# A change to a kernel

A Trainium2 kernel in Tile for eight cores. Each change is traced through the code before it is run; then its result is given, and at the end why.

## The inputs

From the reference program:

~~~python
kernel_name = 'mk_audio_tower_d1_tok_audfeat512_r4_853c15'
~~~

The reference program's inputs, by name, type and shape, before any split over the cores:

~~~text
x: bfloat16 [8, 64, 1000]
L0_tok_W1: bfloat16 [202, 808]
L0_tok_b1: bfloat16 [808]
L0_tok_W2: bfloat16 [808, 128]
L0_tok_b2: bfloat16 [128]
L0_attn_A: bfloat16 [32, 32]
L0_attn_B: bfloat16 [32, 128]
L0_attn_C: bfloat16 [128, 32]
L0_attn_D: bfloat16 [128]
L0_attn_log_dt: bfloat16 [128]
L0_attn_W_out: bfloat16 [128, 128]
L0_attn_b_out: bfloat16 [128]
L0_ffn_Wuz: bfloat16 [256, 128]
L0_ffn_buz: bfloat16 [256]
L0_ffn_Wwz: bfloat16 [256, 256]
L0_ffn_bwz: bfloat16 [256]
L0_ffn_Wur: bfloat16 [256, 128]
L0_ffn_bur: bfloat16 [256]
L0_ffn_Wwr: bfloat16 [256, 256]
L0_ffn_bwr: bfloat16 [256]
L0_ffn_Wu: bfloat16 [256, 128]
L0_ffn_bu: bfloat16 [256]
L0_ffn_Ww: bfloat16 [256, 256]
L0_ffn_bw: bfloat16 [256]
L0_ffn_Wo: bfloat16 [128, 256]
L0_ffn_bo: bfloat16 [128]
~~~

## The kernel

This version passes the check below.

~~~python
import numpy as np
import ml_dtypes
import concourse.bass as bass
import concourse.tile as tile
from concourse import mybir
DT = mybir.dt
AF = mybir.ActivationFunctionType
OP = mybir.AluOpType
ET = mybir.EngineType
F32, F16, BF = DT.float32, DT.float16, DT.bfloat16
L = 320
CHUNKS = [(0, 16), (16, 32), (32, 64), (64, 128), (128, 192), (192, 256), (256, 320)]
NDBL = 19
PI = float(np.pi)
def input_shard_spec():
    return {"x": (("core_a", "core_b", "hbm"), None, None)}
def _dft_table():
    n = np.arange(200)[:, None].astype(np.float64)
    k = np.arange(101)[None, :].astype(np.float64)
    ph = 2 * np.pi * ((n * k) % 200) / 200
    c, s = np.cos(ph), -np.sin(ph)
    s[:, 0] = 0.0
    s[:, 100] = 0.0
    out = np.zeros((128, 2, 2, 2, 101), ml_dtypes.bfloat16)
    for i, m in enumerate((c, s)):
        hi = m.astype(ml_dtypes.bfloat16)
        lo = (m - hi.astype(np.float64)).astype(ml_dtypes.bfloat16)
        for j, w in enumerate((hi, lo)):
            out[:, 0, j, i] = w[:128]
            out[:72, 1, j, i] = w[128:]
    ident = np.eye(128, dtype=ml_dtypes.bfloat16)
    return np.concatenate([ident, out.reshape(128, -1)], axis=1)
def kernel(tc, ins, outs):
    nc = tc.nc
    from contextlib import ExitStack
    with ExitStack() as es:
        sb = es.enter_context(tc.sbuf_pool(name="sb", bufs=1))
        def T(shape, dt, name):
            return sb.tile(shape, dt, name=name)
        mm = nc.tensor.matmul
        V, A_, G = nc.vector, nc.scalar, nc.gpsimd
        table = nc.inline_tensor(_dft_table(), name="dfttab")
        tab = T([128, 128 + 808], BF, "tab")
        x_sb = T([128, 3, 256], BF, "x_sb")
        xr = ins["x"][:, :, :].flatten().rearrange("(t p) -> t p", p=200)
        ld = T([128, 128], BF, "ld")
        a_bf = T([32, 32], BF, "a_bf")
        b_bf = T([32, 128], BF, "b_bf")
        c_bf = T([128, 32], BF, "c_bf")
        d_bf = T([128, 1], BF, "d_bf")
        w1a = T([102, 808], BF, "w1a")
        w1b = T([101, 808], BF, "w1b")
        w2 = T([101, 8, 128], BF, "w2")
        b2bc = T([128, 128], BF, "b2bc")
        bobc = T([128, 128], BF, "bobc")
        wout = T([128, 128], BF, "wout")
        wn = {k: T([128, 2, 256], BF, "wn" + k) for k in "rzc"}
        un = {k: T([128, 2, 128], BF, "un" + k) for k in "rzc"}
        won = T([128, 256], BF, "won")
        biasL = T([128, 3, 256], BF, "biasL")
        boP = T([128, 128], BF, "boP")
        ab16, an16 = T([102, L], F16, "ab16"), T([101, L], F16, "an16")
        ones = T([128, 128], BF, "ones")
        nhalf = T([128, 1], F32, "nhalf")
        tiny = T([128, 1], F32, "tiny")
        G.memset(nhalf[:], -0.5)
        G.memset(tiny[:], 1e-30)
        V.memset(x_sb[:, :, 200:256], 0.0)
        V.memset(ab16[96:102, :], 1.0 / 32)
        V.memset(boP[:], 0.0)
        V.memset(biasL[:], 0.0)
        V.memset(ones[:], 1.0)
        suf = {"r": "r", "z": "z", "c": ""}
        sp, ac = nc.sync, nc.scalar
        sp.dma_start(out=ld[:], in_=ins["L0_attn_log_dt"][:].partition_broadcast(128))
        ac.dma_start(out=tab[:, 0:128], in_=table[:, 0:128])
        nc.gpsimd.dma_start(out=tab[:, 128:], in_=table[:, 128:])
        sp.dma_start(out=a_bf[:], in_=ins["L0_attn_A"][:, :])
        sp.dma_start(out=x_sb[:, 0, 0:200], in_=xr[0:128, :])
        sp.dma_start(out=x_sb[:96, 1:3, 0:200], in_=xr[128:L, :].rearrange("(j p) c -> p j c", p=96))
        sp.dma_start(out=w1b[:], in_=ins["L0_tok_W1"][101:202, :])
        sp.dma_start(out=w1a[0:101, :], in_=ins["L0_tok_W1"][0:101, :])
        sp.dma_start(out=w1a[101:102, :], in_=ins["L0_tok_b1"][:].unsqueeze(0))
        sp.dma_start(out=w2[:], in_=ins["L0_tok_W2"][:, :].rearrange("(c p) d -> p c d", p=101))
        sp.dma_start(out=b2bc[:], in_=ins["L0_tok_b2"][:].partition_broadcast(128))
        sp.dma_start(out=b_bf[:], in_=ins["L0_attn_B"][:, :])
        sp.dma_start(out=wout[:], in_=ins["L0_attn_W_out"][:, :])
        sp.dma_start(out=c_bf[:], in_=ins["L0_attn_C"][:, :])
        sp.dma_start(out=d_bf[:], in_=ins["L0_attn_D"][:].unsqueeze(1))
        sp.dma_start(out=bobc[:], in_=ins["L0_attn_b_out"][:].partition_broadcast(128))
        for k in "rzc":
            sp.dma_start(out=wn[k][:], in_=ins["L0_ffn_Ww" + suf[k]][:, :].rearrange("(h p) d -> p h d", p=128))
            sp.dma_start(out=un[k][:], in_=ins["L0_ffn_Wu" + suf[k]][:, :].rearrange("(h p) d -> p h d", p=128))
        for i, k in enumerate("rzc"):
            sp.dma_start(out=biasL[0:1, i, :], in_=ins["L0_ffn_bu" + suf[k]][:].unsqueeze(0))
            sp.dma_start(out=biasL[1:2, i, :], in_=ins["L0_ffn_bw" + suf[k]][:].unsqueeze(0))
        sp.dma_start(out=won[:], in_=ins["L0_ffn_Wo"][:, :])
        sp.dma_start(out=boP[0:1, :], in_=ins["L0_ffn_bo"][:].unsqueeze(0))
        idb = tab[:, 0:128]
        dft = tab[:, 128:].rearrange("p (k j i f) -> p k j i f", k=2, j=2, i=2)
        id16 = T([128, 128], F16, "id16")
        id32 = T([32, 32], F32, "id32")
        I2 = T([32, 32], F32, "I2")
        pk = es.enter_context(tc.psum_pool(name="pk", bufs=1))
        U = pk.tile([128, 512], F32, name="U")
        X = pk.tile([128, 512], F32, name="X")
        pro = ExitStack()
        pp = pro.enter_context(tc.psum_pool(name="pp", bufs=1))
        pR, pP, pRE, pIM, pH0, pH1 = [pp.tile([128, 512], F32, name="q" + n) for n in ("R", "P", "RE", "IM", "H0", "H1")]
        plan = []
        def op(eng, dur, fn, r, w, pr, rel=0.0):
            plan.append((eng, dur, fn, tuple(r.split()), tuple(w.split()), pr, rel))
        e, dts, mh = T([128, 128], F32, "e"), T([128, 1], F32, "dts"), T([128, 2], F32, "mh")
        M, Msq, Mq, MqT, Xm, XT, Zm, invT = [T([32, 32], F32, n) for n in ("M", "Msq", "Mq", "MqT", "Xm", "XT", "Zm", "invT")]
        ss, Dr = T([32, 1], F32, "ss"), T([32, 1], F32, "Dr")
        Rm = [T([32, 32], F32, f"Rm{i}") for i in range(3)]
        Pm = [T([32, 32], F32, f"Pm{i}") for i in range(2)]
        AbT, BbT = T([128, 128], F16, "AbT"), T([128, 128], F16, "BbT")
        b32 = T([32, 128], F32, "b32")
        qR, qP = pR[:32, 0:32], pP[:32, 0:32]
        AX = mybir.AxisListType.X
        V.memset(AbT[:], 0.0)
        V.memset(BbT[:], 0.0)
        def vop(dur, fn, r, w, pr=0, rel=0.0):
            op("DVE", dur, fn, r, w, pr, rel)
        def pop(dur, fn, r, w, pr=0, rel=0.0):
            op("PE", dur, fn, r, w, pr, rel)
        def aop(dur, fn, r, w, pr=0, rel=0.0):
            op("ACT", dur, fn, r, w, pr, rel)
        def gop(dur, fn, r, w, pr=0, rel=0.0):
            op("POOL", dur, fn, r, w, pr, rel)
        gop(0.23, lambda: G.tensor_copy(id16[:], idb), "", "id16", 3, 12.0)
        gop(0.23, lambda: G.tensor_copy(b32[:], b_bf[:]), "", "b32", 3, 16.0)
        aop(0.1, lambda: A_.preload_act_table_set("natural_log_exp_and_others"), "", "tbl", 0, 9.5)
        aop(0.2, lambda: A_.activation(e[:], ld[:], AF.Exp), "tbl", "e", 0, 10.9)
        vop(0.085, lambda: V.tensor_copy(id32[:], tab[:32, 0:32]), "", "id32", 0, 11.4)
        vop(0.135, lambda: V.tensor_scalar(e[:], e[:], 1e-4, 1.0, op0=OP.max, op1=OP.min), "e", "e")
        vop(0.2, lambda: V.reduce_sum(dts[:], e[:], axis=AX), "e", "dts")
        vop(0.07, lambda: V.tensor_scalar(mh[:, 0:1], dts[:], -0.5 / 128, None, op0=OP.mult), "dts", "mh0")
        vop(0.163, lambda: V.scalar_tensor_tensor(M[:], a_bf[:], mh[:32, 0:1], id32[:], op0=OP.mult, op1=OP.add), "mh0 id32", "M")
        vop(0.1, lambda: V.tensor_tensor(Msq[:], M[:], M[:], op=OP.mult), "M", "Msq")
        vop(0.1, lambda: V.reduce_sum(ss[:], Msq[:], axis=AX), "Msq", "ss")
        gop(0.505, lambda: G.tensor_tensor(Dr[:], ss[:], nhalf[:32, :], op=OP.pow), "ss", "Dr")
        vop(0.07, lambda: V.tensor_scalar(mh[:, 1:2], dts[:], 1.0 / 128, None, op0=OP.mult), "dts", "mh1", 3)
        vop(0.085, lambda: V.tensor_scalar(I2[:], id32[:], 2.0, None, op0=OP.mult), "id32", "I2", 3)
        vop(0.146, lambda: V.tensor_scalar(Mq[:], M[:], Dr[:, 0:1], None, op0=OP.mult), "M Dr", "Mq")
        vop(0.1, lambda: V.transpose(MqT[:], Mq[:]), "Mq", "MqT")
        pop(0.107, lambda: mm(qR, MqT[:], MqT[:], start=True, stop=True), "MqT", "qR")
        vop(0.1, lambda: V.scalar_tensor_tensor(Rm[0][:], qR, -1.0 / 32, id32[:], op0=OP.mult, op1=OP.add), "qR id32", "R0")
        vop(0.1, lambda: V.tensor_tensor(Pm[0][:], Rm[0][:], id32[:], op=OP.add), "R0 id32", "P0")
        def upd(k):
            b = (k + 1) % 3
            pop(0.107, lambda: mm(qP, Rm[b][:], Pm[k % 2][:], start=True, stop=True), f"R{b} P{k % 2}", "qP")
            vop(0.102, lambda: V.tensor_tensor(Pm[1 - k % 2][:], qP, Pm[k % 2][:], op=OP.add), f"qP P{k % 2}", f"P{1 - k % 2}")
        def dbl(k):
            a, b = k % 3, (k + 1) % 3
            pop(0.107, lambda: mm(qR, Rm[a][:], Rm[a][:], start=True, stop=True), f"R{a}", "qR")
            if k > 0:
                upd(k - 1)
            vop(0.098, lambda: V.tensor_copy(Rm[b][:], qR), "qR", f"R{b}")
        for k in range(NDBL):
            dbl(k)
        upd(NDBL - 1)
        P = Pm[NDBL % 2]
        pn = f"P{NDBL % 2}"
        pB = pR[:, 64:96]
        pop(0.107, lambda: mm(qR, Mq[:], P[:], start=True, stop=True), "Mq " + pn, "qR")
        pop(0.107, lambda: mm(qP, P[:], Mq[:], start=True, stop=True), "Mq " + pn, "qP")
        vop(0.098, lambda: V.tensor_scalar(Xm[:], qR, 1.0 / 32, None, op0=OP.mult), "qR", "Xm")
        vop(0.098, lambda: V.tensor_scalar(XT[:], qP, 1.0 / 32, None, op0=OP.mult), "qP", "XT")
        pop(0.107, lambda: mm(qR, MqT[:], Xm[:], start=True, stop=True), "MqT Xm", "qR")
        vop(0.102, lambda: V.tensor_tensor(Zm[:], I2[:], qR, op=OP.subtract), "I2 qR", "Zm")
        pop(0.107, lambda: mm(qP, Zm[:], XT[:], start=True, stop=True), "Zm XT", "qP")
        vop(0.158, lambda: V.tensor_scalar(invT[:], qP, Dr[:, 0:1], None, op0=OP.mult), "qP Dr", "invT")
        pop(0.107, lambda: mm(pB, b32[:], invT[:], start=True, stop=True), "b32 invT", "qR")
        vop(0.102, lambda: V.scalar_tensor_tensor(AbT[:32, 0:32], invT[:], 2.0, id32[:], op0=OP.mult, op1=OP.subtract), "invT id32", "AbT")
        vop(0.158, lambda: V.tensor_scalar(BbT[:, 0:32], pB, mh[:, 1:2], None, op0=OP.mult), "qR mh1", "BbT")
        xT = T([128, 2, 384], BF, "xT")
        xb = X[:, :].bitcast(BF)
        ub = U[:, :].bitcast(BF)
        g16 = T([101, 8, L], F16, "g16")
        h = T([128, 3, 128], F32, "h")
        hb2 = T([128, 3, 128], F32, "hb2")
        x1 = T([128, 3, 128], F16, "x1")
        x1T = T([128, 384], F16, "x1T")
        nj = (128, 128, 64)
        def layernorm(dst, src, nm, eng=None):
            n = src.shape[0]
            p0 = src.base_partition() if callable(src.base_partition) else src.base_partition
            st = T([128, 6], F32, "st" + nm)
            ag = T([128, 2], F32, "ag" + nm)
            rs = T([128, 1], F32, "rs" + nm)
            ve = T([128, 1], F32, "ve" + nm)
            sl = slice(p0, p0 + n)
            ops = [
                lambda: V.bn_stats(st[sl, :], src),
                lambda: V.bn_aggr(ag[sl, :], st[sl, :]),
                lambda: V.tensor_scalar(ve[sl, :], ag[sl, 1:2], 1e-5, None, op0=OP.add),
                lambda: G.tensor_tensor(rs[sl, :], ve[sl, :], nhalf[sl, :], op=OP.pow),
                lambda: (eng or V).tensor_scalar(dst, src, ag[sl, 0:1], rs[sl, 0:1], op0=OP.subtract, op1=OP.mult),
            ]
            return ops
        slices = ((0, 128, (0,)), (128, L, (1, 2)))
        f = {}
        for q, (a, b, js) in enumerate(slices):
            for n in ("re2", "im2", "xa", "sx", "sy", "s", "r", "den", "rec", "ls", "w", "at", "iq", "m", "q0"):
                f[n, q] = T([101, b - a], F32, f"{n}_{q}")
        class Tok:
            def __init__(self, q):
                self.q = q
                self.a, self.b, self.js = slices[q]
                self.pr = 1
                self.n = self.b - self.a
                self.RE, self.IM = ((pRE, pIM), (pH0, pH1))[q][0][:101, 0:self.n], ((pRE, pIM), (pH0, pH1))[q][1][:101, 0:self.n]
            def F(self, nm):
                return f[nm, self.q][:]
            def N(self, names):
                if self.q:
                    names = names.replace("pRE", "pH0").replace("pIM", "pH1")
                return " ".join(x if x in ("pRE", "pIM", "pH0", "pH1", "X", "tbl") else f"{x}.{self.q}" for x in names.split())
            def go(self, kind, dur, fn, r, w, rel=0.0, pr=None):
                op(kind, dur, fn, self.N(r), self.N(w), self.pr if pr is None else max(pr, 0), rel)
            def front(self):
                q, a, b, js, F, RE, IM, go = self.q, self.a, self.b, self.js, self.F, self.RE, self.IM, self.go
                o, n, g, bk, bn = (0, 128, 128, xb, "X") if q == 0 else (0, 192, 96, ub, "U")
                def tr():
                    for i, j in enumerate(js):
                        for kh in range(2):
                            nc.tensor.transpose(bk[:, o + kh * n + i * g:o + kh * n + i * g + g], x_sb[:g, j, kh * 128:kh * 128 + 128], idb[:g, :g])
                def dftmm(dst, i, c):
                    kh, j = c // 2, c % 2
                    mm(dst, dft[:, kh, j, i, :], xT[:, kh, a:b], start=(c == 0), stop=(c == 3))
                op("PE", 0.214 * len(js), tr, "", bn, 0, (11.9, 12.3)[q])
                op("ACT", 0.05 + n * 2 / 1200, lambda: A_.activation(xT[:, :, a:a + n], bk[:, o:o + 2 * n].rearrange("p (k c) -> p k c", k=2), AF.Copy), bn, f"xT.{q}", 0)
                for c in range(4):
                    go("PE", self.n / 1200, lambda c=c: dftmm(RE, 0, c), "xT", "pRE", 12.6, pr=-1)
                for c in range(4):
                    go("PE", self.n / 1200, lambda c=c: dftmm(IM, 1, c), "xT", "pIM", pr=-1)
                d = 0.05 + self.n / 1200
                go("ACT", d, lambda: A_.activation(F("re2"), RE, AF.Square), "pRE", "re2")
                go("ACT", d, lambda: A_.activation(F("im2"), IM, AF.Square), "pIM", "im2")
                go("DVE", 0.065 + self.n / 960, lambda: V.tensor_tensor(F("s"), F("re2"), F("im2"), op=OP.add), "re2 im2", "s")
                go("ACT", d, lambda: A_.activation(F("xa"), RE, AF.Abs), "pRE", "xa")
            def root(self):
                F, go = self.F, self.go
                d, dv = 0.095 + self.n / 1200, 0.065 + self.n / 960
                go("ACT", d, lambda: A_.activation(F("ls"), F("s"), AF.Ln, bias=tiny[:101, 0:1]), "s tbl", "ls")
                go("ACT", d - 0.045, lambda: A_.activation(F("r"), F("ls"), AF.Exp, scale=0.5), "ls tbl", "r")
                go("DVE", dv, lambda: V.tensor_tensor(F("den"), F("r"), F("xa"), op=OP.add), "r xa", "den")
                go("ACT", d - 0.045, lambda: A_.activation(F("ls"), F("den"), AF.Ln), "den tbl", "ls")
                go("ACT", d - 0.045, lambda: A_.activation(F("rec"), F("ls"), AF.Exp, scale=-1.0), "ls tbl", "rec")
            def mid(self):
                q, a, b, F, RE, IM, go = self.q, self.a, self.b, self.F, self.RE, self.IM, self.go
                d, dv, dp = 0.145 + self.n / 1200, 0.065 + self.n / 960, (0.41, 0.546)[q]
                go("ACT", d, lambda: A_.activation(F("sx"), RE, AF.Sign, bias=tiny[:101, 0:1]), "pRE", "sx", pr=2)
                go("DVE", dv, lambda: V.tensor_tensor(F("iq"), IM, F("sx"), op=OP.mult), "pIM sx", "iq", pr=2)
                go("DVE", dv, lambda: V.tensor_tensor(F("w"), F("iq"), F("rec"), op=OP.mult), "iq rec", "w")
                go("ACT", d, lambda: A_.activation(F("sy"), IM, AF.Sign, bias=tiny[:101, 0:1]), "pIM", "sy", pr=2)
                go("POOL", dp, lambda: G.tensor_tensor(F("m"), F("sy"), F("sx"), op=OP.mult), "sx sy", "m", pr=2)
                go("POOL", dp, lambda: G.tensor_tensor(F("q0"), F("sy"), F("m"), op=OP.subtract), "sy m", "q0", pr=2)
                go("ACT", d - 0.05, lambda: A_.activation(ab16[0:101, a:b], F("r"), AF.Copy, scale=1.0 / 32), "r", "ab16", pr=1 + q)
            def arc(self):
                a, b, F, go = self.a, self.b, self.F, self.go
                d, dv = 0.095 + self.n / 1200, 0.065 + self.n / 960
                go("ACT", d, lambda: A_.activation(F("at"), F("w"), AF.Arctan), "w tbl", "at", pr=1 + self.q)
                go("DVE", dv, lambda: V.scalar_tensor_tensor(an16[:, a:b], F("q0"), PI / 4, F("at"), op0=OP.mult, op1=OP.add), "q0 at", "an16", pr=1 + self.q)
            def w1(self):
                q, a, b = self.q, self.a, self.b
                pr = (1, 4)[q]
                for m in range(8):
                    bi = m % 4
                    pm = (pRE, pIM, pH0, pH1)[bi][:101, 0:b - a]
                    bn = ("pRE", "pIM", "pH0", "pH1")[bi]
                    er = T([101, b - a], F32, f"er{q}{m}")
                    def mms(m=m, pm=pm):
                        mm(pm, w1a[:, m * 101:(m + 1) * 101], ab16[:, a:b], start=True, stop=False)
                        mm(pm, w1b[:, m * 101:(m + 1) * 101], an16[:, a:b], start=False, stop=True)
                    op("PE", self.n * 2 / 1200, mms, f"ab16.{q} an16.{q} w1b", bn, pr)
                    op("ACT", 0.05 + self.n / 1200, lambda pm=pm, er=er: A_.activation(er[:], pm, AF.Erf, scale=float(32 / np.sqrt(2))), bn + " tbl", f"er{m}.{q}", pr)
                    op("DVE", 0.065 + self.n / 960, lambda m=m, pm=pm, er=er: V.scalar_tensor_tensor(g16[:, m, a:b], er[:], 1.0, pm, op0=OP.add, op1=OP.mult), f"er{m}.{q} {bn}", f"g{m}.{q}", pr)
        def w2ln(j):
            n = nj[j]
            q = min(j, 1)
            pr = (1, 4, 4)[j]
            ph = (pH0, pH1, pRE)[j][:n, 384:512]
            bn = ("pH0", "pH1", "pRE")[j]
            tb = (U, X, X)[j][:, 448:512].bitcast(F16)
            tn = "UXX"[j]
            for m in range(8):
                op("PE", 0.107, lambda m=m: mm(ph, g16[:, m, j * 128:j * 128 + n], w2[:, m, :], start=(m == 0), stop=(m == 7)), f"g{m}.{q} {bn}", bn, pr, 18.0)
            ln = layernorm(x1[:n, j, :], h[:n, j, :], f"a{j}")
            op("DVE", 0.202, lambda: V.scalar_tensor_tensor(h[:n, j, :], ph, 16.0, b2bc[:n, :], op0=OP.mult, op1=OP.add), bn, f"h{j}", pr)
            op("DVE", 0.202, ln[0], f"h{j}", f"st{j}", pr)
            op("POOL", 0.383, lambda: G.tensor_tensor(hb2[:n, j, :], h[:n, j, :], bobc[:n, :], op=OP.add), f"h{j}", f"hb{j}", pr + 1)
            op("DVE", 0.075, ln[1], f"st{j}", f"ag{j}", pr)
            op("DVE", 0.069, ln[2], f"ag{j}", f"ve{j}", pr)
            op("POOL", 0.505, ln[3], f"ve{j}", f"rs{j}", pr)
            op("DVE", 0.256, ln[4], f"rs{j} ag{j} h{j}", f"x1{j}", pr)
            op("PE", 0.107, lambda: nc.tensor.transpose(tb[:, 0:n], x1[:n, j, :], id16[:n, :n]), f"x1{j} id16", tn, pr)
            op("ACT", 0.158, lambda: A_.activation(x1T[:, j * 128:j * 128 + n], tb[:, 0:n], AF.Copy), tn, f"xt{j}", pr)
        W = {k: T([128, 2, 256], BF, "W" + k) for k in "rzc"}
        UW = T([128, 3, 256], BF, "UW")
        WoT, wtT = T([128, 2, 128], BF, "WoT"), T([128, 128], BF, "wtT")
        WDT, WCT = T([128, 128], F16, "WDT"), T([128, 128], F16, "WCT")
        V.memset(WCT[:], 0.0)
        d32 = T([128, 1], F32, "d32")
        def wprep(k, rel):
            for ih in range(2):
                for oh in range(2):
                    op("PE", 0.107, lambda ih=ih, oh=oh: nc.tensor.transpose(xb[:, ih * 256 + oh * 128:ih * 256 + oh * 128 + 128], wn[k][:, oh, ih * 128:(ih + 1) * 128], idb), "", "X", 3, rel)
            for ih in range(2):
                op("ACT", 0.264, lambda ih=ih: A_.activation(W[k][:, ih, :], xb[:, ih * 256:(ih + 1) * 256], AF.Copy), "X", f"W{k}{ih}", 3)
        def uprep(rel):
            for i, k in enumerate("rzc"):
                for oh in range(2):
                    op("PE", 0.107, lambda i=i, k=k, oh=oh: nc.tensor.transpose(xb[:, i * 256 + oh * 128:i * 256 + oh * 128 + 128], un[k][:, oh, :], idb), "", "X", 3, rel)
            for i in range(3):
                op("ACT", 0.264, lambda i=i: A_.activation(UW[:, i, :], xb[:, i * 256:(i + 1) * 256], AF.Copy), "X", f"UW{i}", 3)
        def oprep(rel):
            for kh in range(2):
                op("PE", 0.107, lambda kh=kh: nc.tensor.transpose(xb[:, kh * 128:kh * 128 + 128], won[:, kh * 128:(kh + 1) * 128], idb), "", "X", 3, rel)
            op("PE", 0.107, lambda: nc.tensor.transpose(xb[:, 256:384], wout[:], idb), "", "X", 3, rel)
            op("ACT", 0.158, lambda: A_.activation(wtT[:], xb[:, 256:384], AF.Copy), "X", "wtT", 3)
            op("ACT", 0.264, lambda: A_.activation(WoT[:].rearrange("p a b -> p (a b)"), xb[:, 0:256], AF.Copy), "X", "WoT", 3)
            op("POOL", 0.124, lambda: G.tensor_copy(d32[:], d_bf[:]), "", "d32", 3, rel)
            op("PE", 0.107, lambda: mm(X[:32, 256:384], c_bf[:], wtT[:], start=True, stop=True), "wtT", "X", 3)
            op("POOL", 0.574, lambda: G.tensor_scalar(WDT[:], wtT[:], d32[:, 0:1], None, op0=OP.mult), "wtT d32", "WDT", 3)
            op("DVE", 0.198, lambda: V.tensor_copy(WCT[:32, :], X[:32, 256:384]), "X", "WCT", 3)
        def hb_mm(j):
            n = nj[j]
            mm(X[:n, 384:512], x1T[:, j * 128:j * 128 + n], WDT[:], start=True, stop=True)
        def hb_add(j):
            n = nj[j]
            V.tensor_tensor(hb2[:n, j, :], X[:n, 384:512], hb2[:n, j, :], op=OP.add)
        uB = lambda a, b: mm(U[:, a:b], BbT[:], x1T[:, a:b], start=(a == 0), stop=True, skip_group_check=True)
        t0, t1 = Tok(0), Tok(1)
        t0.front()
        t1.front()
        t0.root()
        t1.root()
        aop(1.283, lambda: A_.preload_act_table_set("sigmoid_and_others"), "", "tbl", 1)
        vop(0.279, lambda: V.tensor_scalar(w1b[:], w1b[:], 1.0 / 16, None, op0=OP.mult), "", "w1b", 1, 13.8)
        t0.mid()
        t1.mid()
        t0.arc()
        t0.w1()
        wprep("r", 20.0)
        wprep("z", 21.0)
        wprep("c", 22.2)
        oprep(24.5)
        uprep(23.5)
        w2ln(0)
        t1.arc()
        t1.w1()
        pop(0.107, lambda: uB(0, 128), "BbT xt0", "U")
        pop(0.107, lambda: hb_mm(0), "xt0 WDT", "X", 3)
        vop(0.202, lambda: hb_add(0), "X hb0", "hb0", 3)
        def emit_plan():
            n = len(plan)
            deps = [set() for _ in range(n)]
            lw, rd = {}, {}
            for i, (eng, dur, fn, r, w, pr, rel) in enumerate(plan):
                for x in r:
                    if x in lw:
                        deps[i].add((lw[x], 1))
                for x in w:
                    if x in lw:
                        deps[i].add((lw[x], 0))
                    for k in rd.get(x, ()):
                        if k != i:
                            deps[i].add((k, 0))
                for x in r:
                    rd.setdefault(x, []).append(i)
                for x in w:
                    lw[x] = i
                    rd[x] = []
            lat = {"PE": 0.197, "ACT": 0.165, "DVE": 0.145, "POOL": 0.2}
            end, free, order = {}, dict.fromkeys(lat, 0.0), []
            todo = list(range(n))
            while todo:
                cand = []
                for i in todo:
                    if all(d in end for d, _ in deps[i]):
                        eng, dur, fn, r, w, pr, rel = plan[i]
                        t = max([rel, free[eng]] + [end[d] + (0.0 if plan[d][0] == eng and (eng == "PE" or not raw) else lat[plan[d][0]] + (0.1 if pr else 0.0)) for d, raw in deps[i]])
                        cand.append((t, pr, i))
                t0, p0, i0 = min(cand)
                best = min((p, t, i) for t, p, i in cand if t <= t0 + 0.03 and plan[i][0] == plan[i0][0])
                p, t, i = best
                for t2, p2, i2 in cand:
                    if plan[i2][0] == plan[i][0] and p2 < p and p2 <= 1 and t2 < t + plan[i][1] - (0.1 if p2 == 0 else 0.2):
                        p, t, i = p2, t2, i2
                eng, dur = plan[i][0], plan[i][1]
                end[i] = free[eng] = t + dur
                order.append((t, len(order), i))
                todo.remove(i)
            for t, _, i in sorted(order):
                plan[i][2]()
        S = T([128, 384], F16, "S")
        zero = lambda x, d, w="": gop(d, lambda: G.memset(x, 0.0), "", w, 5, 15.0)
        zero(S[:], 0.35, "S")
        hist = T([128, L + 1, 4], F32, "hist")
        V.memset(hist[:, 0, :], 0.0)
        hv = lambda t: hist[:, t, :].rearrange("p (m i) -> p m i", i=2)[:, :, 1]
        hs16 = T([128, 2, 384], F16, "hs16")
        zero(hs16[:], 0.67)
        WS = T([128, 2, 256], F16, "WS")
        two = lambda n, dt: [T([128, 2], dt, n + str(i)) for i in range(2)]
        z, rh = two("z", F32), two("rh", F16)
        four = lambda n: [T([128, 2, 2], F32, n + str(i)) for i in range(2)]
        om, cv = four("om"), four("cv")
        for t in om:
            zero(t[:], 0.03)
        flat = lambda x: x[:].rearrange("p m i -> p (m i)")
        c16 = two("c16", F16)
        vp = [T([128, 2, 2], F16, f"vp{i}") for i in range(2)]
        h1 = T([128, 3, 128], F32, "h1")
        x2 = [T([128, 128], F16, f"x2_{i}") for i in range(2)]
        for t in x2:
            zero(t[:], 0.135)
        x2T = [T([128, 64], F16, f"x2T_{i}") for i in range(2)]
        o32 = T([128, 128], F32, "o32")
        mine = T([128, 3, 128], BF, "mine")
        zero(mine[:], 0.35)
        started = set()
        def wmm(bank, col, w, kh, m, rhs):
            mm(bank[m][:, col:col + 1], w[:, kh, m * 128:(m + 1) * 128], rhs, start=False, stop=True, skip_group_check=True)
        def ssm_mm(k):
            if 0 < k < L:
                mm(U[:, k:k + 1], AbT[:], S[:, k - 1:k], start=False, stop=True, skip_group_check=True)
        def ssm_act(k):
            if k < L:
                A_.activation(S[:, k:k + 1], U[:, k:k + 1], AF.Tanh)
        def bulk(ci, which):
            t0, t1 = CHUNKS[ci]
            for i, k in enumerate("rzc"):
                if k not in which:
                    continue
                for m in range(2):
                    bk = PB[k][m]
                    st = (k, m) not in started
                    started.add((k, m))
                    mm(bk[:, t0:t1], UW[:, i, m * 128:(m + 1) * 128], x2T[ci % 2][:, 0:t1 - t0], start=st, stop=False, skip_group_check=True)
                    mm(bk[:, t0:t1], biasL[:, i, m * 128:(m + 1) * 128], ones[:, 0:t1 - t0], start=False, stop=True, skip_group_check=True)
        def post(ci):
            t0, t1 = CHUNKS[ci]
            j = t0 // 128
            p1 = t1 - j * 128
            p0 = 0 if t1 <= 32 else t0 - j * 128
            sl = slice(p0, p1)
            hh = h1[sl, j, :]
            xx = x2[ci % 2]
            ln = layernorm(xx[sl, :], hh, f"b{ci}", G)
            off = t0 - j * 128
            def a_mm():
                mm(X[:, 0:128], S[:, j * 128:(j + 1) * 128], WCT[:], start=True, stop=True)
            def a_add():
                V.tensor_tensor(hh, X[sl, 0:128], hb2[sl, j, :], op=OP.add)
            def tr():
                mm(X[:, 0:t1 - t0], xx[:], id16[:, off:off + t1 - t0], start=True, stop=True)
            def cp():
                A_.activation(x2T[ci % 2][:, 0:t1 - t0], X[:, 0:t1 - t0], AF.Copy)
            return [
                [("pe", a_mm), ("dve", a_add)],
                [("dve", ln[0])],
                [("dve", ln[1])],
                [("dve", ln[2])],
                [("pool", ln[3]), ("pool", ln[4])],
                [("pe", tr)],
                [("act", cp), ("pe", lambda: bulk(ci, "r"))],
                [("pe0", lambda: bulk(ci, "c")), ("pe", lambda: bulk(ci, "z"))],
            ]
        def outp(t0, t1):
            j = t0 // 128
            sl = slice(t0 - j * 128, t1 - j * 128)
            def cv():
                A_.activation(hs16[:, :, t0:t1], hist[:, t0 + 1:t1 + 1, :].rearrange("p t (m i) -> p m t i", i=2)[:, :, :, 1], AF.Copy)
            def om_():
                for kh in range(2):
                    mm(X[:, 0:128], hs16[:, kh, j * 128:(j + 1) * 128], WoT[:, kh, :], start=(kh == 0), stop=False)
                mm(X[:, 0:128], ones[:], boP[:], start=False, stop=True)
            def sg():
                A_.activation(o32[sl, :], X[sl, 0:128], AF.Sigmoid)
            def ad():
                G.tensor_tensor(mine[sl, j, :], o32[sl, :], h1[sl, j, :], op=OP.add)
            return [[("act", cv)], [("pe", om_)], [("act", sg)], [("pool", ad)]]
        sched = {}
        def place(start, items):
            for i, it in enumerate(items):
                for slot, f in it:
                    sched.setdefault((start + i, slot), []).append(f)
        def run(t, slot):
            for f in sched.get((t, slot), []):
                f()
        nssm = CHUNKS[0][1]
        for k in range(nssm):
            if k:
                pop(0.027, lambda k=k: ssm_mm(k), "S AbT U", "U")
            aop(0.052, lambda k=k: ssm_act(k), "U", "S")
        w2ln(1)
        w2ln(2)
        with tc.manual_schedule(engines={ET.PE, ET.Activation, ET.DVE, ET.Pool}):
            emit_plan()
            pro.close()
            ps = es.enter_context(tc.psum_pool(name="ps", bufs=1))
            RR = ps.tile([128, 2, 512], F32, name="RR")
            CC = ps.tile([128, 2, 512], F32, name="CC")
            ZZ = ps.tile([128, 2, 512], F32, name="ZZ")
            PB = {k: (b[:, 0, :], b[:, 1, :]) for k, b in (("r", RR), ("c", CC), ("z", ZZ))}
            for it in post(0):
                for s in ("act", "pe", "pe0", "dve", "dve0", "pool"):
                    for slot, f in it:
                        if slot == s:
                            f()
            cur = nssm
            ci = 1
            tnow = 0
            for ci in range(1, len(CHUNKS)):
                done = (CHUNKS[ci][1] - nssm + 1) // 2
                place(done, post(ci))
            place(1, [[("pe", lambda: uB(128, L))], [("pe", lambda: hb_mm(1))], [("dve", lambda: hb_add(1))], [("pe", lambda: hb_mm(2))], [("dve", lambda: hb_add(2))]])
            for t0 in range(0, 256, 64):
                place(t0 + 66 if t0 + 66 + 4 <= L else L, outp(t0, t0 + 64))
            for t in range(L):
                a, b = t % 2, 1 - t % 2
                RP = slice(408 + 2 * a, 410 + 2 * a)
                if t > 0:
                    for kh in range(2):
                        for m in range(2):
                            wmm(PB["r"], t, WS, kh, m, c16[b][:, kh:kh + 1])
                    ssm_act(cur)
                    cur += 1
                    for kh in range(2):
                        V.tensor_tensor(vp[b][:, kh, 1:2], om[b][:, kh, 1:2], c16[b][:, kh:kh + 1], op=OP.mult)
                    V.tensor_tensor_scan(hist[:, t, :], flat(om[b]), flat(cv[b]), 0.0, op0=OP.mult, op1=OP.add)
                    for kh, m in ((0, 1), (1, 0), (1, 1)):
                        wmm(PB["z"], t, W["z"], kh, m, vp[b][:, kh, 0:1])
                    ssm_mm(cur)
                    for kh in range(2):
                        for m in range(2):
                            wmm(PB["z"], t, W["z"], kh, m, vp[b][:, kh, 1:2])
                    A_.activation(RR[:, 0, RP], RR[:, :, t], AF.Sigmoid)
                    ssm_act(cur)
                    cur += 1
                    run(t, "dve0")
                    V.tensor_tensor(rh[a][:], RR[:, 0, RP], hv(t), op=OP.mult)
                A_.activation(om[a][:, 0, 1:2], ZZ[:, 0, t:t + 1], AF.Sigmoid, scale=-1.0)
                A_.activation(z[a][:], ZZ[:, :, t], AF.Sigmoid)
                A_.activation(om[a][:, 1, 1:2], ZZ[:, 1, t:t + 1], AF.Sigmoid, scale=-1.0)
                G.tensor_tensor(vp[a][:, :, 0], z[a][:], hv(t), op=OP.mult)
                G.tensor_tensor(cv[a][:, :, 1], z[a][:], hv(t), op=OP.mult)
                run(t, "pool")
                run(t, "pe0")
                ssm_mm(cur)
                if t > 0:
                    for m in range(2):
                        for kh in range(2):
                            wmm(PB["c"], t, W["c"], kh, m, rh[a][:, kh:kh + 1])
                if t < L - 1:
                    A_.activation(WS[:, 0, 192:256], W["r"][:, 0, 192:256], AF.Copy, scale=om[a][:, 0, 1:2])
                run(t, "act")
                for m in range(2):
                    A_.activation(c16[a][:, m:m + 1], PB["c"][m][:, t:t + 1], AF.Tanh)
                A_.activation(cv[a][:, :, 0], CC[:, :, t], AF.Tanh)
                run(t, "pe")
                if t < L - 1:
                    run(t, "dve")
                    V.tensor_scalar(WS[:, 0, 0:192], W["r"][:, 0, 0:192], om[a][:, 0, 1:2], None, op0=OP.mult)
                    V.tensor_scalar(WS[:, 1, :], W["r"][:, 1, :], om[a][:, 1, 1:2], None, op0=OP.mult)
                    for kh in range(2):
                        for m in range(2):
                            wmm(PB["r"], t + 1, W["r"], kh, m, vp[a][:, kh, 0:1])
                    wmm(PB["z"], t + 1, W["z"], 0, 0, vp[a][:, 0, 0:1])
                else:
                    run(t, "dve")
            a = (L - 1) % 2
            V.tensor_tensor_scan(hist[:, L, :], flat(om[a]), flat(cv[a]), 0.0, op0=OP.mult, op1=OP.add)
            for t in range(L, L + 8):
                for s in ("pe0", "act", "pe", "dve", "dve0", "pool"):
                    run(t, s)
            for it in outp(256, 320):
                for slot, f in it:
                    f()
        every = T([128, 8, 384], BF, "every")
        with tc.collective(replica_groups=[list(range(8))], shared_outs=[every[:]], sems=1) as cc:
            (recv,) = cc.sems
            cc.remote_dma_broadcast_einops(every[:], mine[:].rearrange("p a b -> p (a b)"), remote_sem=recv, repeat="R p f -> S p R f")
            cc.wait_inc(recv, 16, acquire=[every[:]])
        out = outs[0]
        ev = every[:].rearrange("p r (j d) -> p r j d", j=3)
        for j in range(2):
            (nc.sync if j else nc.scalar).dma_start(out=out[:, j * 128:(j + 1) * 128, :].rearrange("r p d -> p r d"), in_=ev[:, :, j, :])
        nc.sync.dma_start(out=out[:, 256:320, :].rearrange("r p d -> p r d"), in_=ev[:64, :, 2, :])
~~~

## The check

Each version is built for the chip and then run in the instruction-level simulator with its race detector on. The run must end, and the outputs must be finite and agree with the reference within bounds. A version can fail by a data race, a semaphore race, a deadlock, NaN or inf, wrong values, a read of memory that it has not written, or a refusal by the build. The simulator fills memory that was never written with NaN and refuses most reads of bytes that still belong to an earlier tile. Tile gives a tile its slot at its first write; tiles of one tag take their slots in the order in which the code first writes them, while other ready work may be reordered; a deadlock over slots is found when the kernel is built. The race detector takes semaphore waits and drains, with what follows from them, as order. Queue order serves between TensorE's matmuls and transposes, except in the row-tile case below; on another engine it does not order a compute instruction's write after an earlier compute instruction's read, whatever the distance. It also counts as data races, when nothing orders them, two engines on one PSUM bank and 32-partition quadrant, reads included; two matmuls from different row tiles of one tiling mode into one bank and quadrant; and two Pool instructions in which different Q7 cores both read or both write the same 16 partitions, the cores being counted from each operand's start partition. A wait on an engine's compute instruction covers its earlier compute instructions. Most reads of SBUF or PSUM bytes last written under another tensor's name are refused, padding included.

## Change 1, to the kernel above

~~~diff
--- before.py
+++ after.py
@@ -9,7 +9,7 @@
 ET = mybir.EngineType
 F32, F16, BF = DT.float32, DT.float16, DT.bfloat16
 L = 320
-CHUNKS = [(0, 16), (16, 32), (32, 64), (64, 128), (128, 192), (192, 256), (256, 320)]
+CHUNKS = [(0, 8), (8, 16), (16, 24), (24, 40), (40, 72), (72, 128), (128, 192), (192, 256), (256, 320)]
 NDBL = 19
 PI = float(np.pi)
 def input_shard_spec():
@@ -445,45 +445,63 @@
         def post(ci):
             t0, t1 = CHUNKS[ci]
             j = t0 // 128
+            off = t0 - j * 128
             p1 = t1 - j * 128
-            p0 = 0 if t1 <= 32 else t0 - j * 128
-            sl = slice(p0, p1)
-            hh = h1[sl, j, :]
+            hh = h1[:p1, j, :]
             xx = x2[ci % 2]
-            ln = layernorm(xx[sl, :], hh, f"b{ci}", G)
-            off = t0 - j * 128
+            ln = layernorm(xx[:p1, :], hh, f"b{ci}", V if ci < 2 else G)
             def a_mm():
                 mm(X[:, 0:128], S[:, j * 128:(j + 1) * 128], WCT[:], start=True, stop=True)
             def a_add():
-                V.tensor_tensor(hh, X[sl, 0:128], hb2[sl, j, :], op=OP.add)
+                V.tensor_tensor(hh, X[:p1, 0:128], hb2[:p1, j, :], op=OP.add)
             def tr():
-                mm(X[:, 0:t1 - t0], xx[:], id16[:, off:off + t1 - t0], start=True, stop=True)
+                mm(X[:, 256:256 + t1 - t0], xx[:], id16[:, off:off + t1 - t0], start=True, stop=True)
             def cp():
-                A_.activation(x2T[ci % 2][:, 0:t1 - t0], X[:, 0:t1 - t0], AF.Copy)
+                A_.activation(x2T[ci % 2][:, 0:t1 - t0], X[:, 256:256 + t1 - t0], AF.Copy)
+            b = lambda which: (lambda: bulk(ci, which))
+            if ci == 0:
+                pop(0.107, a_mm, "S WCT", "X")
+                vop(0.202, a_add, "X hb0", "h1")
+                vop(0.202, ln[0], "h1", "lnst")
+                vop(0.075, ln[1], "lnst", "lnag")
+                vop(0.07, ln[2], "lnag", "lnve")
+                gop(0.505, ln[3], "lnve", "lnrs")
+                vop(0.256, ln[4], "lnrs lnag h1", "lnx")
+                pop(0.053, tr, "lnx", "X")
+                aop(0.057, cp, "X", "x2T0")
+                return None
+            if ci == 1:
+                return [
+                    [("pe", a_mm)],
+                    [("dve0", a_add), ("dve", ln[0])],
+                    [("dve0", ln[1]), ("dve0", ln[2]), ("pool", ln[3])],
+                    [("dve0", ln[4]), ("pe0", tr), ("act", cp), ("pe", b("rcz"))],
+                ]
             return [
-                [("pe", a_mm), ("dve", a_add)],
-                [("dve", ln[0])],
-                [("dve", ln[1])],
-                [("dve", ln[2])],
-                [("pool", ln[3]), ("pool", ln[4])],
+                [("pe", a_mm)],
+                [("dve0", a_add)],
+                [("dve0", ln[0]), ("dve", ln[1])],
+                [("dve0", ln[2]), ("pool", ln[3])],
+                [("pool", ln[4])],
                 [("pe", tr)],
-                [("act", cp), ("pe", lambda: bulk(ci, "r"))],
-                [("pe0", lambda: bulk(ci, "c")), ("pe", lambda: bulk(ci, "z"))],
+                [("act1", cp), ("pe0", b("r")), ("pe", b("c"))],
+                [("pe0", b("z"))],
             ]
         def outp(t0, t1):
             j = t0 // 128
             sl = slice(t0 - j * 128, t1 - j * 128)
             def cv():
                 A_.activation(hs16[:, :, t0:t1], hist[:, t0 + 1:t1 + 1, :].rearrange("p t (m i) -> p m t i", i=2)[:, :, :, 1], AF.Copy)
-            def om_():
+            def om_a():
                 for kh in range(2):
-                    mm(X[:, 0:128], hs16[:, kh, j * 128:(j + 1) * 128], WoT[:, kh, :], start=(kh == 0), stop=False)
-                mm(X[:, 0:128], ones[:], boP[:], start=False, stop=True)
+                    mm(X[:, 128:256], hs16[:, kh, j * 128:(j + 1) * 128], WoT[:, kh, :], start=(kh == 0), stop=False)
+            def om_b():
+                mm(X[:, 128:256], ones[:], boP[:], start=False, stop=True)
             def sg():
-                A_.activation(o32[sl, :], X[sl, 0:128], AF.Sigmoid)
+                A_.activation(o32[sl, :], X[sl, 128:256], AF.Sigmoid)
             def ad():
                 G.tensor_tensor(mine[sl, j, :], o32[sl, :], h1[sl, j, :], op=OP.add)
-            return [[("act", cv)], [("pe", om_)], [("act", sg)], [("pool", ad)]]
+            return [[("act1", cv), ("pe", om_a)], [("pe0", om_b)], [("act1", sg), ("pool", ad)]]
         sched = {}
         def place(start, items):
             for i, it in enumerate(items):
@@ -497,6 +515,7 @@
             if k:
                 pop(0.027, lambda k=k: ssm_mm(k), "S AbT U", "U")
             aop(0.052, lambda k=k: ssm_act(k), "U", "S")
+        post(0)
         w2ln(1)
         w2ln(2)
         with tc.manual_schedule(engines={ET.PE, ET.Activation, ET.DVE, ET.Pool}):
@@ -507,18 +526,14 @@
             CC = ps.tile([128, 2, 512], F32, name="CC")
             ZZ = ps.tile([128, 2, 512], F32, name="ZZ")
             PB = {k: (b[:, 0, :], b[:, 1, :]) for k, b in (("r", RR), ("c", CC), ("z", ZZ))}
-            for it in post(0):
-                for s in ("act", "pe", "pe0", "dve", "dve0", "pool"):
-                    for slot, f in it:
-                        if slot == s:
-                            f()
+            bulk(0, "rzc")
             cur = nssm
             ci = 1
             tnow = 0
             for ci in range(1, len(CHUNKS)):
                 done = (CHUNKS[ci][1] - nssm + 1) // 2
                 place(done, post(ci))
-            place(1, [[("pe", lambda: uB(128, L))], [("pe", lambda: hb_mm(1))], [("dve", lambda: hb_add(1))], [("pe", lambda: hb_mm(2))], [("dve", lambda: hb_add(2))]])
+            place(1, [[("pe", lambda: uB(128, L))], [("pe", lambda: hb_mm(1))], [("dve0", lambda: hb_add(1))], [("pe", lambda: hb_mm(2))], [("dve0", lambda: hb_add(2))]])
             for t0 in range(0, 256, 64):
                 place(t0 + 66 if t0 + 66 + 4 <= L else L, outp(t0, t0 + 64))
             for t in range(L):
@@ -530,6 +545,7 @@
                             wmm(PB["r"], t, WS, kh, m, c16[b][:, kh:kh + 1])
                     ssm_act(cur)
                     cur += 1
+                    run(t, "act1")
                     for kh in range(2):
                         V.tensor_tensor(vp[b][:, kh, 1:2], om[b][:, kh, 1:2], c16[b][:, kh:kh + 1], op=OP.mult)
                     V.tensor_tensor_scan(hist[:, t, :], flat(om[b]), flat(cv[b]), 0.0, op0=OP.mult, op1=OP.add)
@@ -576,7 +592,7 @@
             a = (L - 1) % 2
             V.tensor_tensor_scan(hist[:, L, :], flat(om[a]), flat(cv[a]), 0.0, op0=OP.mult, op1=OP.add)
             for t in range(L, L + 8):
-                for s in ("pe0", "act", "pe", "dve", "dve0", "pool"):
+                for s in ("act1", "pe", "pe0", "pool"):
                     run(t, s)
             for it in outp(256, 320):
                 for slot, f in it:
~~~

### Trace

1. Hunks in order.
 - `CHUNKS`: nine chunks, the first (0, 8), so `nssm` = 8; every `done` step moves.
 - `post`: `hh`, `xx` and the LN now start at partition 0 (`[:p1]`); the transpose moves from X columns 0:128 to 256:; chunks 0 and 1 run the LN's last op on VectorE; chunk 0 becomes plan entries; the slot lists are rewritten, with a new slot `act1`.
 - `outp`: X columns 128:256; the accumulation is split into `om_a` and `om_b`, in different time steps.
 - `post(0)` is called before `w2ln(1)`; the inline run of post(0) is replaced by `bulk(0, "rzc")`.
 - `hb_add` moves to `dve0`; `run(t, "act1")` is added; the tail loop's slot list shrinks to `act1, pe, pe0, pool`.

2. S columns against `done`. At t=0 `ssm_mm(8)` runs. Each t>0 issues `ssm_act` twice, so after step t, columns below 8+2t exist. For chunk 1, `done` = (16-8+1)//2 = 4, giving 16 columns. Chunk 2: 8 gives 24. Chunk 5: 60 gives 128. Chunk 8: 156 gives 320. `a_mm` sits in slot `pe`, after both `ssm_act` calls of that step. The columns are there.

3. Is each bulk issued before its column is read?
 - Chunk 1 runs at t=4..7: `a_mm` 4, `a_add` and ln[0] 5, ln[1], ln[2] and ln[3] 6, then ln[4], `tr`, `cp` and bulk at 7. Within t=7 the loop runs dve0, pe0, act, pe in that order. Column 8 is first read at t=8.
 - Chunk 2 runs at 8..15: ln[4] 12, `tr` 13, `cp` 14 in act1, r in pe0 and c in pe at 14, z at 15. Column 16 is read at t=16.
 - Chunk 3 is 16..23 for column 24; chunk 4 is 32..39 for 40; chunk 5 is 60..67 for 72; chunk 6 is 92..99 for 128; chunk 7 is 124..131 for 192; chunk 8 is 156..163 for 256.
 Chunks 1 to 4 finish in the step just before use, with no step to spare, but all are in time.
 `wmm(PB["r"], t + 1, ...)` at t=7 comes after `run(t, "pe")`. Even in another order it would merely add, since only the first matmul per bank has `start=st` true, from `started`, and that is now in `bulk(0, "rzc")`.

4. Does the split `om_a`/`om_b` lose its partial sum? The Trainium skill's PSUM page says a `first_mm` matmul clears the written bits of the whole bank on its quadrants, so on a chip a start=True matmul into other columns of X between the two would turn `om_b` into an overwrite on those quadrants. Chunk 5: `a_mm` 60, `tr` 65; chunk 7: 124 and 129; chunk 6: 92 and 97; chunk 8: 156 and 161. At 66 and 67 the post contributes only `bulk`, into RR, CC and ZZ. `hb_mm` is at t=2 and 4. Nothing starts in X between the halves. The final `outp(256, 320)` runs its functions in list order: cv, om_a, om_b, sg, ad.

5. Columns of X: `a_mm` 0:128, `om` 128:256, `tr` 256:320 at most, `hb_mm` 384:512. Does a start=True to another range damage waiting data? Only bits are cleared, not data. At t=4 the pe list is chunk 1's `a_mm` then `hb_mm(2)`; at t=5 dve0 runs `a_add` then `hb_add(2)`. At t=66 `cp` in act1 is issued before `om_a`. Engines sharing the bank are one tile X, and Tile orders those accesses by bank. No conflict.

6. Partition-0 LN. Chunk 7 (192, 256): j=1, p1=128, off=64; it rewrites h1 rows 0..63 with the same sum of the same S columns and hb2. Chunk 6: p1=64. Chunk 8: j=2, p1=64, matching nj[2]=64 for hb2. hb2 for j=1 and 2 is completed at t=3 and t=5, well before 93 and 157. `id16[:, off:off+width]` selects the chunk's rows; other rows of `xx` are finite values, multiplied by zero. x2T is 64 wide, enough.

7. Plan ordering of post(0). Names: "S WCT" to "X" (S last written by `ssm_act(7)`, WCT by oprep); "X hb0" after `hb_add(0)`; then h1, lnst, lnag, lnve, lnrs, lnx, X, x2T0. `w2ln(1)`'s transposes write "X" after that. What orders the unnamed `zero(t[:], 0.135)` of x2 before "lnx"? It has no plan name, so emission order alone decides; were it emitted later, it would erase rows 0..7. The zeros have rel 15.0, and all Pool zeros total about 1.7 µs. "lnx" follows w2ln(0) (rel 18.0 and its erf/LN chain), uB, and eight `ssm` steps of several tenths each with their latencies. Pool has only short jobs then, and the override for priority ≤ 1 needs an urgent op almost ready, so Pool takes the zeros in its idle stretches. `min(cand)` picks by earliest time, so a memset ready on an idle Pool cannot be passed over for microseconds. The x2 zeros are emitted well before lnx. S's zero is named "S".

8. PSUM and late names. `post(0)` runs before PB exists, but chunk 0 returns before any bulk call; `b` is only a closure. `bulk(0, "rzc")` follows `PB = ...`, with x2T[0][:, 0:8] written by the plan's `cp`. pp closes after emit_plan and ps takes its six banks, with pk's two making eight.

9. Legality and slots. ln[4] on VectorE is a tensor_scalar from fp32 SBUF to fp16, with two fp32 [P,1] scalars: legal. GpSimd ops touch only SBUF, all operands of each starting at one partition. Matmuls with 8-column fp16 outputs write fp32 PSUM. The st/ag/rs/ve tiles of two more chunks are tiny. `act1` runs only for t>0; its first use is t=14. The tail slots lack dve, act and dve0, but the last post item is at 163 and the last outp at 260, so nothing is left there.

10. outp inputs. At t=66 `cv` reads hist 1..64, last written by the scan of t=64. hs16's unfilled columns are zero by plan. `sg` at 68 reads X 128:256 after `om_b` at 67, and `ad` reads h1 rows written at step 61 or earlier. For t0=64, h1 rows 64..127 are likewise from 61.

11. U. `uB(128, L)` at t=1 uses start=False on columns whose bits uB(0,128) cleared; S column 128 is reached only at t=60. All accesses follow one program order, no tag here holds two tiles and `pp` closes after its last access, so Tile's waits point backwards and no cycle arises.

12. Weighing: no fault found. The riskiest new access is `om_b` accumulating one step after `om_a`; it is closed by `[("pe", tr)]` falling at 65 and 129, before `om_a` at 66 and 130. Second is the unnamed x2 zero, closed by rel 15.0 against the late "lnx". The forecast is a pass.

Verdict before the run: it passes the check (chance of passing: 85 in 100).

### Result

The version passed the check.

## Why change 1 passed

A near version read memory that it had not written, or went out of bounds:

~~~text
concourse.bass_interp.WorkerFailure: Worker process crashed during simulation: 1 (exit code 1), 2 (exit code 1), 3 (exit code 1), 4 (exit code 1), 5 (exit code 1), 6 (exit code 1), 7 (exit code 1), 8 (exit code 1)
Worker 1 raised RuntimeError: Attempt to read data for sbuf tensor veb1_680 (id: 160) accessed memory that's uninitialized
(The other workers' errors are in this exception's `raised`, and on stderr.)
~~~

From that version to this one:

~~~diff
--- before.py
+++ after.py
@@ -475,5 +475,5 @@
                     [("pe", a_mm)],
                     [("dve0", a_add), ("dve", ln[0])],
-                    [("dve0", ln[1]), ("dve", ln[2]), ("pool", ln[3])],
+                    [("dve0", ln[1]), ("dve0", ln[2]), ("pool", ln[3])],
                     [("dve0", ln[4]), ("pe0", tr), ("act", cp), ("pe", b("rcz"))],
                 ]
~~~

The place where it could most easily have broken is chunk 1's LayerNorm at t=6. `done` is (16-8+1)//2 = 4, so the third list item runs at t=6.

Within a step the loop runs `act1`, `dve0`, `pool`, `pe0`, `act`, `pe`, `dve`. `ln[3]` is `G.tensor_tensor(rs[sl, :], ve[sl, :], ...)` in slot `pool`; `ln[2]` writes `ve`. The line that holds is `[("dve0", ln[1]), ("dve0", ln[2]), ("pool", ln[3])]`: the write is issued before the read, so Tile sees a read after a write and adds the wait.

The near version had `("dve", ln[2])`. There Pool's read of `ve` came before its only write, so no earlier write existed to wait for. Its message names `veb1_680`: tile name "ve" plus `f"b{ci}"` with ci=1, uninitialized. It does not name the reading instruction; from the code it is `ln[3]`. Chunks 2 to 8 already had `("dve0", ln[2]), ("pool", ln[3])`.

The deciding rule comes from the code's slot order; the message confirms it. The split `om_a`/`om_b` also holds: no `start=True` matmul into X falls between them.

On a chip. No chip run of this version is shown, and a pass in the simulator leaves that open.

The trace in hindsight. The forecast was right, but the deciding order was not tested. Step 3 puts "ln[1], ln[2] and ln[3] 6" together and for chunk 1 lists slots only for t=7; whether `ln[2]` precedes `ln[3]` inside t=6 is left open.

Step 4: "the post contributes only `bulk`" is false at t=66, where `cp` also runs in `act1` and reads X; step 5 has it right.

Step 9: "8-column fp16 outputs" is false: `tr` has fp16 operands and an F32 output in X.

Step 1: "from X columns 0:128" is false for the transpose: the old `tr` wrote `X[:, 0:t1 - t0]`, at most 64 columns.

Step 11: "S column 128 is reached only at t=60" is one step early: `ssm_mm(128)` runs at t=60 on U, and `ssm_act(128)` writes S column 128 at t=61. The conclusion stands.

Step 7's emission order of the x2 zeros is an estimate, not a worked schedule; the pass settles that no harm came of it in the simulator. Its sum of 1.7 µs recounts as 1.70.

To carry over. When a change moves the stages of a chain among named slots of a loop, write down the slots' order inside one step and check that each stage's writer comes before its reader there, not only that the step numbers agree.
